# A change to a kernel

A Trainium2 kernel in Tile. Each change is traced through the code before it is run; then its result is given, and at the end why.

## The reference

~~~python
import numpy as np
import jax
import jax.numpy as jnp
def _softmax(x, axis=-1):
    return jax.nn.softmax(x, axis=axis)
def _gelu(x):
    return jax.nn.gelu(x, approximate=True)
def _silu(x):
    return jax.nn.silu(x)
def _sigmoid(x):
    return jax.nn.sigmoid(x)
def _layernorm(x, axis=-1, eps=1e-05):
    m = jnp.mean(x, axis=axis, keepdims=True)
    v = jnp.var(x, axis=axis, keepdims=True)
    return (x - m) / jnp.sqrt(v + eps)
def _scatter_add(tgt, idx, src, axis=0):
    return tgt.at[idx].add(src)
def _segment_sum(src, seg, n):
    return jax.ops.segment_sum(src, seg, n)
kernel_name = 'mk_flamingo_gated_d1_seqx_r2_4541a5'
def setup_inputs(seed: int=0):
    np.random.seed(seed)
    _w = jnp.asarray
    def _rec_inputs():
        import jax
        import jax.numpy as jnp
        _rk = jax.random.key(seed)
        x = 7.22e-05 + 1 * jax.random.normal(jax.random.fold_in(_rk, 1), (32, 224, 512), jnp.float32)
        _lenS = 224 - jax.random.randint(jax.random.fold_in(_rk, 7), (32,), 0, max(1, 224 // 4) + 1, jnp.int32)
        _lenS2 = 750 - jax.random.randint(jax.random.fold_in(_rk, 8), (32,), 0, max(1, 750 // 4) + 1, jnp.int32)
        _ctx_768P = jax.random.normal(jax.random.fold_in(_rk, 11), (32, 16, 384), jnp.float32)
        _ctx_768c = jax.random.dirichlet(jax.random.fold_in(_rk, 511), 0.3 * jnp.ones((16,), jnp.float32), (32, 750))
        _ctx_768t = jnp.einsum('bsk,bkd->bsd', _ctx_768c, _ctx_768P)
        _ctx_768t = _ctx_768t * jax.lax.rsqrt(jnp.mean(jnp.square(_ctx_768t)) + 1e-12) * 0.953939
        ctx_768 = 2.09791e-05 + 1.00001 * (_ctx_768t + 0.3 * jax.random.normal(jax.random.fold_in(_rk, 611), (32, 750, 384), jnp.float32))
        _validS = jnp.arange(224)[None, :] < _lenS[:, None]
        _validS2 = jnp.arange(750)[None, :] < _lenS2[:, None]
        _causal = jnp.tril(jnp.ones((224, 224), dtype=bool))
        mask_BxS_bk0 = jnp.logical_not(jnp.broadcast_to(_validS[:, :], (32, 224)))
        _g = jax.random.normal(jax.random.fold_in(_rk, 9001), (2, 1), jnp.float32)
        _g = jnp.sign(_g) * jnp.maximum(jnp.abs(_g), 1.0) + (_g == 0) * 1.0
        g_xattn = _g[0]
        g_ffn = _g[1]
        return (x, ctx_768, mask_BxS_bk0, g_xattn, g_ffn)
    x, ctx_768, mask_BxS_bk0, g_xattn, g_ffn = _rec_inputs()
    def _L0_xattn_setup():
        import jax, jax.numpy as jnp
        import numpy as np
        NUM_HEADS = 16
        key = jax.random.key(seed)
        k1, k2, k3, k4, k5 = jax.random.split(key, 5)
        B, N, C = (4, 1024, 512)
        N2, Cy = (512, 384)
        x = jax.random.normal(k1, (B, N, C), dtype=jnp.float32)
        y = jax.random.normal(k2, (B, N2, Cy), dtype=jnp.float32)
        pad_mask = jax.random.randint(k3, (B, N), 0, 2).astype(jnp.bool_)
        Wq = jax.random.normal(k4, (C, C), dtype=jnp.float32) * C ** (-0.5)
        Wkv = jax.random.normal(k5, (2 * C, Cy), dtype=jnp.float32) * Cy ** (-0.5)
        return {'x': x, 'y': y, 'pad_mask': pad_mask, 'Wq': Wq, 'Wkv': Wkv}
    _L0_xattn_all = _L0_xattn_setup()
    _L0_xattn_in = {k: v for k, v in _L0_xattn_all.items() if k in ('Wq', 'Wkv')}
    del _L0_xattn_all
    def _L0_ffn_setup():
        import jax, jax.numpy as jnp
        import numpy as np
        EPS = 1e-05
        def rmsnorm(x):
            return x * jax.lax.rsqrt(jnp.mean(x * x, axis=-1, keepdims=True) + EPS)
        def act_quant(x):
            scale = 127.0 / jnp.clip(jnp.max(jnp.abs(x), axis=-1, keepdims=True), 1e-05)
            q = jnp.clip(jnp.round(x * scale), -128.0, 127.0) / scale
            return x + jax.lax.stop_gradient(q - x)
        def weight_quant(w):
            scale = 1.0 / jnp.clip(jnp.mean(jnp.abs(w)), 1e-05)
            q = jnp.clip(jnp.round(w * scale), -1.0, 1.0) / scale
            return w + jax.lax.stop_gradient(q - w)
        def bitlinear(x, w, b):
            xq = act_quant(rmsnorm(x))
            wq = weight_quant(w)
            return jnp.einsum('bsd,fd->bsf', xq, wq) + b
        key = jax.random.key(seed)
        k0, k1, k2 = jax.random.split(key, 3)
        B, S, D, F = (2, 4096, 512, 2048)
        x = jax.random.normal(k0, (B, S, D), dtype=jnp.float32)
        w1 = jax.random.normal(k1, (F, D), dtype=jnp.float32) * (1.0 / np.sqrt(D))
        b1 = jnp.zeros((F,), dtype=jnp.float32)
        w2 = jax.random.normal(k2, (D, F), dtype=jnp.float32) * (1.0 / np.sqrt(F))
        b2 = jnp.zeros((D,), dtype=jnp.float32)
        return {'x': x, 'w1': w1, 'b1': b1, 'w2': w2, 'b2': b2}
    _L0_ffn_all = _L0_ffn_setup()
    _L0_ffn_in = {k: v for k, v in _L0_ffn_all.items() if k in ('w1', 'b1', 'w2', 'b2')}
    del _L0_ffn_all
    return {'x': x, 'ctx_768': ctx_768, 'mask_BxS_bk0': mask_BxS_bk0, 'g_xattn': g_xattn, 'g_ffn': g_ffn, 'L0_xattn_Wq': _L0_xattn_in['Wq'], 'L0_xattn_Wkv': _L0_xattn_in['Wkv'], 'L0_ffn_w1': _L0_ffn_in['w1'], 'L0_ffn_b1': _L0_ffn_in['b1'], 'L0_ffn_w2': _L0_ffn_in['w2'], 'L0_ffn_b2': _L0_ffn_in['b2']}
def reference(x, ctx_768, mask_BxS_bk0, g_xattn, g_ffn, L0_xattn_Wq, L0_xattn_Wkv, L0_ffn_w1, L0_ffn_b1, L0_ffn_w2, L0_ffn_b2):
    import jax
    import jax.numpy as jnp
    def _L0_xattn_ref(x, y, pad_mask, Wq, Wkv):
        import jax, jax.numpy as jnp
        import numpy as np
        NUM_HEADS = 16
        B, N, C = x.shape
        N2 = y.shape[1]
        H = NUM_HEADS
        d = C // H
        scale = d ** (-0.5)
        q = (x @ Wq.T).reshape(B, N, H, d).transpose(0, 2, 1, 3)
        kv = (y @ Wkv.T).reshape(B, N2, 2, H, d).transpose(2, 0, 3, 1, 4)
        k, v = (kv[0], kv[1])
        attn = jnp.einsum('bhnd,bhmd->bhnm', q * scale, k)
        attn = jnp.where(pad_mask[:, None, :, None], attn, jnp.float32(-1000000000.0))
        attn = jax.nn.softmax(attn, axis=-1)
        out = jnp.einsum('bhnm,bhmd->bhnd', attn, v)
        return out.transpose(0, 2, 1, 3).reshape(B, N, C)
    def _L0_ffn_ref(x, w1, b1, w2, b2):
        import jax, jax.numpy as jnp
        import numpy as np
        EPS = 1e-05
        def rmsnorm(x):
            return x * jax.lax.rsqrt(jnp.mean(x * x, axis=-1, keepdims=True) + EPS)
        def act_quant(x):
            scale = 127.0 / jnp.clip(jnp.max(jnp.abs(x), axis=-1, keepdims=True), 1e-05)
            q = jnp.clip(jnp.round(x * scale), -128.0, 127.0) / scale
            return x + jax.lax.stop_gradient(q - x)
        def weight_quant(w):
            scale = 1.0 / jnp.clip(jnp.mean(jnp.abs(w)), 1e-05)
            q = jnp.clip(jnp.round(w * scale), -1.0, 1.0) / scale
            return w + jax.lax.stop_gradient(q - w)
        def bitlinear(x, w, b):
            xq = act_quant(rmsnorm(x))
            wq = weight_quant(w)
            return jnp.einsum('bsd,fd->bsf', xq, wq) + b
        h = bitlinear(x, w1, b1)
        h = jax.nn.gelu(h, approximate=False)
        return bitlinear(h, w2, b2)
    x = x + jnp.tanh(g_xattn[0]) * _L0_xattn_ref(_layernorm(x, axis=-1), ctx_768, mask_BxS_bk0, L0_xattn_Wq, L0_xattn_Wkv)
    x = x + jnp.tanh(g_ffn[0]) * _L0_ffn_ref(_layernorm(x, axis=-1), L0_ffn_w1, L0_ffn_b1, L0_ffn_w2, L0_ffn_b2)
    return x
_drawn_inputs = setup_inputs
def setup_inputs(seed=0):
    import zlib
    import numpy as np
    out = dict(_drawn_inputs(seed))
    spreads = {'L0_ffn_b1': (0.0, 0.1), 'L0_ffn_b2': (0.0, 0.1)}
    factors = {}
    for name, (base, spread) in spreads.items():
        noise = np.random.default_rng([zlib.crc32(name.encode()), seed]).standard_normal(out[name].shape)
        drawn = base * np.exp(spread * noise) if base else spread * noise
        out[name] = jnp.asarray(drawn.astype(out[name].dtype))
    for name, factor in factors.items():
        out[name] = (out[name] * factor).astype(out[name].dtype)
    return out
~~~

## The kernel

This version passes the check below. Parts that the changes do not touch are left out, as marked.

~~~python
from contextlib import ExitStack
import concourse.bass as bass
import concourse.tile as tile
from concourse import mybir
from concourse._compat import with_exitstack
from concourse.masks import make_identity
F32 = mybir.dt.float32
BF16 = mybir.dt.bfloat16
FP8 = mybir.dt.float8e4
I32 = mybir.dt.int32
U8 = mybir.dt.uint8
AF = mybir.ActivationFunctionType
ALU = mybir.AluOpType
AX = mybir.AxisListType
PSUM = bass.MemoryType.PSUM
DRAM = bass.MemoryType.DRAM
EPS = 1e-5
MAGIC = 12582912.0
# ... lines 19 to 35 left out
):
# ... lines 37 to 44 left out
    gp, sp = Ordered(nc.gpsimd), Ordered(nc.sync)
    P = 128
    B, S, D = x.shape
    CY, M = ctxT.shape[1], ctxT.shape[2]
    F = w1T.shape[1]
    NT = B * S
    NQ = 2
    CP = S // NQ
    H, DH = 16, 32
    HG = P // DH
    NG = H // HG
    NKC = 6
    KC = M // NKC
    MH = M // 2
    NDC, NYC, NFC = D // P, CY // P, F // P
    assert NQ * CP == S and NKC * KC == M and KC <= P and NT % P == 0
# ... lines 61 to 67 stand in the diff
    identb = const.tile([P, P], BF16, name="identb")
    nc.vector.tensor_copy(identb, ident)
    ones = const.tile([P, P], F32, name="ones")
    nc.vector.memset(ones, 1.0)
# ... lines 72 to 80 left out
    nc.vector.tensor_scalar(qscale, qscale, DH ** -0.5, None, ALU.mult)
    w1q = wts.tile([P, NDC, F], FP8, name="w1q")
    w2q = wts.tile([P, NFC, D], FP8, name="w2q")
    wmean = const.tile([P, 2], F32, name="wmean")
# ... lines 85 to 90 stand in the diff
        a = pool.tile([P, n], F32, tag=f"{tag}_a", name=f"{tag}_a")[:p]
        m = pool.tile([P, n], F32, tag=f"{tag}_m", name=f"{tag}_m")[:p]
        gp = small[0]
        gp.tensor_scalar(
# ... lines 95 to 97 left out
        for _ in range(3):
# ... lines 99 to 108 left out
    def pool(name, bufs, space=None):
        kw = {} if space is None else {"space": space}
        return es.enter_context(tc.tile_pool(name=name, bufs=bufs, **kw))
    wp = pool("wqkv", 1)
# ... lines 113 to 119 stand in the diff
    accp = pool("acc", 2)
    smp = pool("small", 2)
    op = pool("o", 1)
# ... lines 123 to 128 stand in the diff
    ps_s = pool("ps_s", 1, PSUM)
    ps_m = pool("ps_m", 4, PSUM)
    wq_sb = wp.tile([P, NDC, D], F32, name="wq_sb")
    wkv_sb = wp.tile([P, NYC, 2 * D], F32, name="wkv_sb")
    ones3 = wp.tile([P, P], BF16, name="ones3")
    dve.memset(ones3, 1.0)
    nbs = [wp.tile([CP, NQ, HG, DH], BF16, name=f"nb{i}") for i in range(2)]
    for nb in nbs:
        gp.memset(nb, 0.0)
    b1_sb = wp.tile([P, F], F32, name="b1_sb")
# ... lines 139 to 145 stand in the diff
        y_of[b] = yp.tile([P, NYC, M], F32, tag="y", name=f"y_{b}")
        for i in range(pieces):
            keys = slice(i * M // pieces, (i + 1) * M // pieces)
            sp.dma_start(
                y_of[b][:, :, keys], ctxT[b].rearrange("(c p) m -> p c m", p=P)[:, :, keys]
            )
    def load_x(b):
        x_of[b] = xp.tile([CP, NQ, D], F32, tag="x", name=f"x_{b}")
        sp.dma_start(x_of[b], x[b].rearrange("(t p) d -> p t d", p=CP))
    def load_xT(b):
        xT_of[b] = xtp.tile([P, NDC, S], F32, tag="xT", name=f"xTb_{b}")
# ... lines 157 to 168 left out
    def q_units(b):
# ... lines 170 to 172 left out
        rb = smp.tile([P, S], F32, tag="rb", name=f"rb_{b}")
# ... lines 174 to 179 left out
        def scale():
# ... lines 181 to 183 left out
        def spread():
            if b == 0:
# ... lines 186 to 189 left out
                        start=True, stop=True,
                    )
                act.copy(rb, pr.rearrange("p t n -> p (t n)"))
# ... lines 193 to 199 stand in the diff
                pe.matmul(
                    pq[:, :S], wq_sb[:, c, g * P : (g + 1) * P], xT_of[b][:, c, :],
# ... lines 202 to 208 stand in the diff
        def piece(half):
            pk = ps_m.tile([P, 512], F32, tag="m", name=f"pk_{b}_{g}_{half}")
            for c in range(NYC):
                pe.matmul(
                    pk[:, :MH], wkv_sb[:, c, g * P : (g + 1) * P],
                    y_of[b][:, c, half * MH : (half + 1) * MH],
                    start=(c == 0), stop=(c == NYC - 1),
                )
            act.copy(kT[:, half * MH : (half + 1) * MH], pk[:, :MH])
        return [lambda h=h: piece(h) for h in range(2)]
    def v_piece(b, hv, i, only=None):
        if (b, hv) not in v_of:
            v_of[b, hv] = vp.tile([KC, NKC, D // 2], F32, tag="v", name=f"v_{b}_{hv}")
        v = v_of[b, hv]
        cols = slice(D + hv * D // 2, D + (hv + 1) * D // 2)
        pv = ps_m.tile([P, 2, D // 2], F32, tag="m", name=f"pv_{b}_{hv}_{i}_{only}")
        part = slice(0, 2) if only is None else slice(only, only + 1)
        for a in range(2)[part]:
            kc = 2 * i + a
            for c in range(NYC):
                pe.matmul(
                    pv[:KC, a, :], y_of[b][:, c, kc * KC : (kc + 1) * KC], wkv_sb[:, c, cols],
                    start=(c == 0), stop=(c == NYC - 1),
                )
        to = v[:, 2 * i : 2 * i + 2, :]
        if i % 2:
            dve.tensor_copy(to[:, part], pv[:KC, part])
        else:
            act.copy(to[:, part], pv[:KC, part])
# ... lines 238 to 244 left out
        qT, kT = q_of[b], k_of[b, g]
# ... lines 246 to 267 left out
    def minus_max(n):
        b, g = steps[n]
        nb = nbs[n % 2]
        w = smp.tile([CP, NQ, HG, 3], F32, tag="nm", name=f"nm_{b}_{g}")
        dve.tensor_reduce(
            w[:, :, :, 0].rearrange("p t j -> p j t"),
            mx_of.pop((b, g)).rearrange("p j (t a) -> p j t a", a=2), AX.X, ALU.max, negate=True,
        )
        for i in range(3):
            with nc.allow_low_precision(reason="the three parts add up to the maximum exactly"):
                dve.tensor_reduce(nb[:, :, :, i], w[:, :, :, : i + 1], AX.X, ALU.add)
            if i < 2:
                dve.tensor_reduce(
                    w[:, :, :, i + 1], nb[:, :, :, i : i + 1], AX.X, ALU.add, negate=True
                )
    def turn_max(n):
        b, g = steps[n]
        pn = ps_m.tile([P, NQ, CP], BF16, tag="m", name=f"pn_{b}_{g}")
        for t in range(NQ):
            pe.transpose(
                pn[:, t, :], nbs[n % 2][:, t].rearrange("p j r -> p (j r)"), identb[:CP, :CP]
            )
        nT = smp.tile([P, S], BF16, tag="nT", name=f"nT_{b}_{g}")
        act.copy(nT, pn.rearrange("p t n -> p (t n)"))
        nT_of[b, g] = nT
    def weights(b, g, u):
        qT, kT, nT = q_of[b], k_of[b, g], nT_of[b, g]
# ... lines 295 to 302 left out
        for i in range(2):
            c = 2 * u + i
            for j in range(HG):
                rows = slice(j * DH, (j + 1) * DH)
# ... lines 307 to 313 left out
        p_of[b, g, u] = p
        if u == 0:
            acc_of[b, g] = accp.tile([KC, HG, S], F32, tag="acc", name=f"acc_{b}_{g}")
# ... lines 317 to 323 stand in the diff
        po = ps_m.tile([P, 512], F32, tag="m", name=f"po_{b}_{g}")
        po_of[b, g] = po
        v = v_of[b, g // 2]
        for c in range(NKC):
            for j in range(HG):
                at = ((g % 2) * HG + j) * DH
                pe.matmul(
                    po[j * DH : (j + 1) * DH, :S], v[:, c, at : at + DH],
                    p_of[b, g, c // 2][:, j, c % 2, :],
                    start=(c == 0), stop=(c == NKC - 1),
# ... lines 334 to 371 stand in the diff
        tot = const.tile([P, 2], F32, name="wtot")
        held = {}
        def fetch(which, i, tag):
            wl = hp.tile([P, F // 2], F32, tag="h", name=f"{tag}_{which}_{i}")
# ... lines 376 to 387 left out
        def add_up(which, i):
            wl, _ = held.pop(("wa", which, i))
# ... lines 390 to 392 left out
        def mean():
# ... lines 394 to 399 left out
            dve.tensor_tensor(w127[:, 1:2], w127[:, 1:2], tg[:, 1:2], ALU.mult)
            dve.tensor_scalar(b2g, b2g, tg[:, 1:2], None, ALU.mult)
        def quantise(which, i):
# ... lines 403 to 409 stand in the diff
            def one(n=n, wi=wi):
                if n + 1 < len(every):
                    fetch(*every[n + 1], "wa")
# ... lines 413 to 418 left out
        for n, wi in enumerate(every):
            def two(n=n, wi=wi):
                if n + 1 < len(every):
                    fetch(*every[n + 1], "wb")
# ... lines 423 to 428 stand in the diff
    def quant_scales(s, r, amax, n, tag, unit):
        a = smf.tile([P, n], F32, tag=f"{tag}_am", name=f"{tag}_am")
        c = smf.tile([P, n], F32, tag=f"{tag}_c", name=f"{tag}_c")
# ... lines 432 to 440 left out
        if n == 1:
            small[0].tensor_scalar(c, c, 127.0, r, ALU.mult, ALU.mult)
        else:
# ... lines 444 to 465 stand in the diff
            for t in range(TG):
                dve.bn_stats(st[:, t, :], s["xg"][:, t, :])
                dve.bn_aggr(s["mv"][:, t, :], st[:, t, :])
        def a_rsqrt():
            ve = smf.tile([P, TG], F32, tag="ve2", name=f"ve2_{i}")
            s["nm"] = smf.tile([P, TG], F32, tag="nm2", name=f"nm2_{i}")
            small[0].tensor_scalar(s["nm"], s["mv"][:, :, 0], -1.0, None, ALU.mult)
# ... lines 473 to 483 stand in the diff
        def a_scales(k):
            if k == 0:
                s["sa"] = quant_scales(s, s["r"], s["amax"], TG, "qa", w127[:, 0:1])
# ... lines 487 to 509 stand in the diff
            ph = ps_m.tile([P, 512], F32, tag="m", name=f"ph_{i}_{t}_{f}")
            for k in range(NDC):
                pe.matmul(
# ... lines 513 to 515 left out
            dve.scalar_tensor_tensor(
                s["h", t][:, cols], ph, s["qa"][1][:, t : t + 1], b1_sb[:, cols],
                ALU.mult, ALU.add,
            )
# ... lines 520 to 525 stand in the diff
            act.activation(junk, h, AF.Square, accum_out=s["ssq", t])
        def b_max(t, half):
            cols = slice(half * F // 2, (half + 1) * F // 2)
# ... lines 529 to 532 left out
        def c_scales(t, k):
            if k == 0:
                hmax = smf.tile([P, 1], F32, tag="hmax", name=f"hmax_{i}_{t}")
                dve.tensor_reduce(hmax, s["hm", t], AX.X, ALU.max)
                u = smf.tile([P, 1], F32, tag="u3", name=f"u3_{i}_{t}")
                small[0].tensor_scalar(u, s["ssq", t], 1.0 / F, EPS, ALU.mult, ALU.add)
                r = rsqrt(smf, u, 1, P, "r3")
                s["sb", t] = quant_scales(s, r, hmax, 1, f"qb{t}", w127[:, 1:2])
# ... lines 541 to 550 stand in the diff
        def c_matmul(t, half):
            cols = slice(half * D // 2, (half + 1) * D // 2)
            po = ps_m.tile([P, D // 2], F32, tag="m", name=f"po2_{i}_{t}_{half}")
# ... lines 554 to 558 left out
            dve.scalar_tensor_tensor(o, po, s[f"qb{t}"][1], o, ALU.mult, ALU.add)
        def c_store(t):
            at = (i * TG + t) * P
# ... lines 562 to 573 stand in the diff
            ("round", 2, "grid", 0, 1.1, 0, a_round),
            ("turn", 0, "round", 0, 0, 0, a_turn),
        ]
        parts = [first]
        for t in range(TG):
            part = []
# ... lines 580 to 599 left out
            part.append((f"out{t}", 1, f"c{t}1", 0, 0, 0, lambda t=t: c_store(t)))
            parts.append(part)
# ... lines 602 to 615 stand in the diff
            self.slot = 0
            self.parts = []
            self.next = 0
# ... lines 619 to 651 stand in the diff
                        self.parts += [[self.next, part] for part in ffn_units(self.next)]
                        self.next += 1
                found = next(
# ... lines 655 to 664 left out
                if found is None:
                    break
                (pair, units), unit = found
# ... lines 668 to 686 stand in the diff
            left = {}
# ... lines 688 to 694 stand in the diff
            behind = {
# ... lines 696 to 701 stand in the diff
                for part in self.parts:
# ... lines 703 to 725 stand in the diff
    w_q = wqT.rearrange("(c p) e -> p c e", p=P)
    load_x(0)
    sp.dma_start(wkv_sb[:, :, :P], w_kv[:, :, :P])
# ... lines 729 to 738 left out
    norm, q0 = q_units(0)
    ks = k_units(0, 0) + k_units(0, 1)
    for unit in norm[:2] + ks[:2] + norm[2:]:
# ... lines 742 to 750 left out
    maxima(0, 0, 2)
    minus_max(0)
    dve.tensor_scalar(wkv_sb[:, :, D:], wkv_sb[:, :, D:], tg[:, 0:1], None, ALU.mult)
# ... lines 754 to 765 stand in the diff
        def put(k, us, fn, first=False):
            slots[k].append((us, fn))
            if first:
                quick.append(fn)
        def put_values(*ks):
            if v_left:
# ... lines 772 to 816 stand in the diff
            for unit in early:
                unit()
            if wunits:
# ... lines 820 to 833 stand in the diff
):
    import numpy as np
# ... lines 836 to 838 left out
    B, S, D = x.shape
# ... lines 840 to 856 left out
    for name, a in ins.items():
        a = np.ascontiguousarray(a)
        arrays[f"in_{name}"] = a
        args.append(
            nc.dram_tensor(f"in_{name}", a.shape, mybir.dt.from_np(a.dtype), kind="ExternalInput").ap()
        )
    args.append(nc.dram_tensor("out", (B * S, D), F32, kind="ExternalOutput").ap())
# ... lines 864 to 867 left out
~~~

## The check

Each version is built for the chip and then run in the instruction-level simulator with its race detector on. The run must end, and the outputs must be finite and agree with the reference within bounds. A version can fail by a data race, a semaphore race, a deadlock, NaN or inf, wrong values, a read of memory that it has not written, or a refusal by the build. The simulator fills memory that was never written with NaN and refuses most reads of bytes that still belong to an earlier tile. Tile gives a tile its slot at its first write; tiles of one tag take their slots in the order in which the code first writes them, while other ready work may be reordered; a deadlock over slots is found when the kernel is built.

## Change 1, to the kernel above

~~~diff
--- before.py
+++ after.py
@@ -61,7 +61,7 @@
     const = ctx.enter_context(tc.tile_pool(name="const", bufs=1))
     wts = ctx.enter_context(tc.tile_pool(name="wts", bufs=1))
     dram = ctx.enter_context(tc.tile_pool(name="dram", bufs=1, space=DRAM))
-    x1_d = dram.tile([NT, D], F32, name="x1_d")
+    o_d = dram.tile([NT, D], F32, name="o_d")
     r_d = dram.tile([B, S], F32, name="r_d")
     ident = const.tile([P, P], F32, name="ident")
     make_identity(nc, ident)
@@ -85,6 +85,7 @@
     wscale = const.tile([P, 2], F32, name="wscale")
     magic = const.tile([P, 1], F32, name="magic")
     nc.vector.memset(magic, -MAGIC)
+    warm = const.tile([P, 1], F32, name="warm")
     small = [gp]
     def rsqrt(pool, v, n, p, tag):
         y = pool.tile([P, n], F32, tag=f"{tag}_y", name=f"{tag}_y")[:p]
@@ -113,7 +114,7 @@
     yp = pool("y", 2)
     vp = pool("v", 3)
     kp = pool("k", 3)
-    xp = pool("x", 3)
+    xp = pool("x", 2)
     xtp = pool("xT", 1)
     qp = pool("q", 2)
     pp = pool("p", 4)
@@ -123,6 +124,7 @@
     HB, XG = 2, 2
     hp = pool("h", HB)
     xgp = pool("xg", XG)
+    ogp = pool("og", 1)
     smf = pool("smallf", 3)
     fp = pool("f", 1)
     htp = pool("hT", 2)
@@ -139,7 +141,7 @@
     b2g = wp.tile([P, D], F32, name="b2g")
     w127 = wp.tile([P, 2], F32, name="w127")
     x_of, y_of, xT_of, q_of, k_of, v_of = {}, {}, {}, {}, {}, {}
-    mx_of, nT_of, p_of, acc_of, po_of = {}, {}, {}, {}, {}
+    mx_of, nT_of, p_of, acc_of, po_of, yo_of = {}, {}, {}, {}, {}, {}
     steps = [(b, g) for b in range(B) for g in range(NG)]
     N = len(steps)
     def load_y(b, pieces=1):
@@ -193,7 +195,9 @@
                 return
             with nc.allow_non_contiguous_dma(reason="one number of each token"):
                 sp.dma_start(r_d[b].rearrange("(t p) -> p t", p=CP), ve)
-            sp.dma_start(rb, r_d[b].partition_broadcast(P))
+        def take():
+            if b:
+                sp.dma_start(rb, r_d[b].partition_broadcast(P))
         def q_piece(g):
             pq = ps_m.tile([P, 512], F32, tag="m", name=f"pq_{b}_{g}")
             for c in range(NDC):
@@ -202,7 +206,7 @@
                     start=(c == 0), stop=(c == NDC - 1),
                 )
             dve.tensor_tensor(qT[:, g, :], pq[:, :S], rb, ALU.mult)
-        return [stats, scale, spread], [lambda g=g: q_piece(g) for g in range(NG)]
+        return [stats, scale, spread, take], [lambda g=g: q_piece(g) for g in range(NG)]
     def k_units(b, g):
         kT = kp.tile([P, M], F32, tag="kT", name=f"kT_{b}_{g}")
         k_of[b, g] = kT
@@ -317,7 +321,7 @@
         acc = acc_of[b, g]
         if u == 0:
             gp.tensor_tensor(acc, p[:, :, 0, :], p[:, :, 1, :], ALU.add)
-        else:
+        elif (b, g, u) != (*steps[-1], 2):
             for i in range(2):
                 gp.tensor_tensor(acc, acc, p[:, :, i, :], ALU.add)
     def values(b, g):
@@ -334,38 +338,35 @@
                 )
     def sums(b, g):
         po, acc = po_of[b, g], acc_of.pop((b, g))
+        parts = [acc]
+        if (b, g) == steps[-1]:
+            parts += [p_of[b, g, 2][:, :, i, :] for i in range(2)]
+        for i, part in enumerate(parts):
+            for j in range(HG):
+                pe.matmul(
+                    po[j * DH : (j + 1) * DH, S : 2 * S], ones[:KC, :DH], part[:, j, :],
+                    start=(i == 0), stop=(i == len(parts) - 1),
+                )
+        oT = op.tile([P, 2, S // DH, DH], F32, tag="oT", name=f"oT_{b}_{g}")
+        dve.transpose(oT.rearrange("p a c d -> p (a c d)"), po[:, : 2 * S])
+        rd = op.tile([P, S // DH], F32, tag="rd", name=f"rd_{b}_{g}")
+        dve.reciprocal(rd, oT[:, 1, :, 0])
+        po_of[b, g] = oT, rd
+    def finish(b, g):
+        oT, rd = po_of.pop((b, g))
+        yo = op.tile([P, S // DH, DH], F32, tag="yo", name=f"yo_{b}_{g}")
+        gp.tensor_tensor(
+            yo, oT[:, 0], rd.unsqueeze(2).to_broadcast([P, S // DH, DH]), ALU.mult
+        )
+        yo_of[b, g] = yo
+    def store(b, g):
+        yo = yo_of.pop((b, g))
         for j in range(HG):
-            pe.matmul(
-                po[j * DH : (j + 1) * DH, S : 2 * S], ones[:KC, :DH], acc[:, j, :],
-                start=True, stop=True,
-            )
-        oT = op.tile([P, 2 * S], F32, tag="oT", name=f"oT_{b}_{g}")
-        act.copy(oT, po[:, : 2 * S])
-        po_of[b, g] = oT
-    def finish(b, g):
-        oT = po_of.pop((b, g))
-        pyt = ps_m.tile([P, 2, NQ, P], F32, tag="m", name=f"pyt_{b}_{g}")
-        for a in range(2):
-            for t in range(NQ):
-                at = a * S + t * CP
-                pe.transpose(pyt[:CP, a, t, :], oT[:, at : at + CP], ident)
-        rd = smp.tile([CP, NQ, HG], F32, tag="rd", name=f"rd_{b}_{g}")
-        dve.reciprocal(
-            rd, pyt[:CP, 1].rearrange("p t (j d) -> p t j d", j=HG)[:, :, :, 0]
-        )
-        yo = op.tile([CP, NQ, P], F32, tag="yo", name=f"yo_{b}_{g}")
-        dve.tensor_tensor(
-            yo.rearrange("p t (j d) -> p t j d", j=HG),
-            pyt[:CP, 0].rearrange("p t (j d) -> p t j d", j=HG),
-            rd.unsqueeze(3).to_broadcast([CP, NQ, HG, DH]),
-            ALU.mult,
-        )
-        cols = slice(g * P, (g + 1) * P)
-        gp.tensor_tensor(x_of[b][:, :, cols], x_of[b][:, :, cols], yo, ALU.add)
-    def store(b):
-        sp.dma_start(
-            x1_d[b * S : (b + 1) * S, :].rearrange("(t p) d -> p t d", p=CP), x_of[b]
-        )
+            cols = slice(g * P + j * DH, g * P + (j + 1) * DH)
+            sp.dma_start(
+                o_d[b * S : (b + 1) * S, cols].rearrange("(c r) d -> r c d", r=DH),
+                yo[j * DH : (j + 1) * DH],
+            )
     def weight_units():
         NW = 8
         parts = const.tile([P, 2, NW], F32, name="wparts")
@@ -403,7 +404,7 @@
             wl, to = held.pop(("wb", which, i))
             dve.tensor_scalar(wl, wl, wscale[:, which : which + 1], 1.0, ALU.mult, ALU.min)
             dve.tensor_scalar(wl, wl, -1.0, MAGIC, ALU.max, ALU.add)
-            dve.tensor_scalar(to, wl, -MAGIC, None, ALU.add, saturate=False)
+            act.activation(to, wl, AF.Identity, bias=magic, saturate=False)
         every = [(w, i) for w in range(2) for i in range(NW)]
         units = [lambda: fetch(*every[0], "wa")]
         for n, wi in enumerate(every):
@@ -423,6 +424,7 @@
                 quantise(*wi)
             units.append(two)
         return units
+    draining = []
     NTI = NT // P
     TG = 2
     NF = NTI // TG
@@ -444,22 +446,32 @@
             small[0].tensor_scalar(c, c, 127.0, None, ALU.mult)
             small[0].tensor_tensor(c, c, r, ALU.mult)
         small[0].tensor_scalar(a, a, unit, None, ALU.mult)
+    def rounded(to, of):
+        if small[0] is dve:
+            dve.tensor_scalar(to, of, -MAGIC, None, ALU.add)
+        else:
+            act.activation(to, of, AF.Identity, bias=magic)
     def ffn_units(i):
         s = {}
         rows = slice(i * TG * P, (i + 1) * TG * P)
         def a_load():
-            s["xg"] = xgp.tile([P, TG, D], F32, tag="xg", name=f"xg_{i}")
+            if i >= NF - 2:
+                both = yp.tile([P, NYC * M], F32, tag="y", name=f"xo_{i}")
+                both = both[:, : 2 * TG * D].rearrange("p (a t d) -> p a t d", a=2, t=TG)
+                s["xg"], s["og"] = both[:, 0], both[:, 1]
+            else:
+                s["xg"] = xgp.tile([P, TG, D], F32, tag="xg", name=f"xg_{i}")
+                s["og"] = ogp.tile([P, TG, D], F32, tag="og", name=f"og_{i}")
+            sp.dma_start(
+                s["xg"],
+                x.rearrange("b s d -> (b s) d")[rows, :].rearrange("(t p) d -> p t d", p=P),
+            )
             if i < NF - 1:
-                sp.dma_start(s["xg"], x1_d[rows, :].rearrange("(t p) d -> p t d", p=P))
-                return
-            at = rows.start
-            while at < rows.stop:
-                (q, p), (t, to) = divmod(at, CP), divmod(at - rows.start, P)
-                n = min(CP - p, P - to)
-                sp.dma_start(
-                    s["xg"][to : to + n, t, :], x_of[q // NQ][p : p + n, q % NQ, :]
-                )
-                at += n
+                a_fetch()
+        def a_fetch():
+            sp.dma_start(s["og"], o_d[rows, :].rearrange("(t p) d -> p t d", p=P))
+        def a_add():
+            small[0].tensor_tensor(s["xg"], s["xg"], s.pop("og"), ALU.add)
         def a_stats():
             st = smf.tile([P, TG, 6], F32, tag="st2", name=f"st2_{i}")
             s["mv"] = smf.tile([P, TG, 2], F32, tag="mv2", name=f"mv2_{i}")
@@ -473,11 +485,18 @@
             small[0].tensor_scalar(ve, s["mv"][:, :, 1], 1.0 + EPS, EPS * EPS, ALU.mult, ALU.add)
             s["r"] = rsqrt(smf, ve, TG, P, "r2")
         def a_norm():
-            s["xc"] = fp.tile([P, TG, D], F32, tag="xc", name=f"xc_{i}")
+            if i < NF - 2:
+                s["xc"] = fp.tile([P, TG, D], F32, tag="xc", name=f"xc_{i}")
+            else:
+                both = vp.tile([P, NKC * D // 2], F32, tag="v", name=f"xc_{i}")
+                s["xc"] = both[:, : TG * D].rearrange("p (t d) -> p t d", t=TG)
+                s["xq"] = both[:, TG * D :].bitcast(BF16).rearrange("p (t d) -> p t d", t=TG)
             for t in range(TG):
-                act.activation(
-                    s["xc"][:, t, :], s["xg"][:, t, :], AF.Identity, bias=s["nm"][:, t : t + 1]
-                )
+                to, of, by = s["xc"][:, t, :], s["xg"][:, t, :], s["nm"][:, t : t + 1]
+                if small[0] is dve:
+                    dve.tensor_scalar(to, of, by, None, ALU.add)
+                else:
+                    act.activation(to, of, AF.Identity, bias=by)
         def a_max():
             s["amax"] = smf.tile([P, TG], F32, tag="amax2", name=f"amax2_{i}")
             dve.tensor_reduce(s["amax"], s["xc"], AX.X, ALU.max, apply_absolute_value=True)
@@ -487,23 +506,33 @@
             next(s["sa"], None)
         def a_grid():
             for t in range(TG):
-                gp.tensor_scalar(
+                small[0].tensor_scalar(
                     s["xc"][:, t, :], s["xc"][:, t, :], s["qa"][0][:, t : t + 1], MAGIC,
                     ALU.mult, ALU.add,
                 )
         def a_bias():
             for t in range(TG):
-                gp.tensor_tensor(s["xg"][:, t, :], s["xg"][:, t, :], b2g, ALU.add)
+                small[0].tensor_tensor(s["xg"][:, t, :], s["xg"][:, t, :], b2g, ALU.add)
         def a_round():
-            s["xq"] = fp.tile([P, TG, D], BF16, tag="xq", name=f"xq_{i}")
-            act.activation(s["xq"], s["xc"], AF.Identity, bias=magic)
+            if i < NF - 2:
+                s["xq"] = fp.tile([P, TG, D], BF16, tag="xq", name=f"xq_{i}")
+            rounded(s["xq"], s["xc"])
         def a_turn():
-            s["xT"] = fp.tile([P, TG, NDC, P], BF16, tag="xT", name=f"xT_{i}")
+            if i < NF - 2:
+                s["xT"] = fp.tile([P, TG, NDC, P], BF16, tag="xT", name=f"xT_{i}")
+            else:
+                kT = kp.tile([P, M], F32, tag="kT", name=f"xT_{i}")[:, : TG * D // 2]
+                s["xT"] = kT.bitcast(BF16).rearrange("p (t c n) -> p t c n", t=TG, c=NDC)
             for t in range(TG):
                 sp.dma_start_transpose(s["xT"][:, t], s["xq"][:, t, :])
         def b_matmul(t, f):
             if f == 0:
-                s["h", t] = hp.tile([P, F], F32, tag="h", name=f"h_{i}_{t}")
+                if i == NF - 2:
+                    s["h", t] = (
+                        wq_sb.rearrange("p c e -> p (c e)"), wkv_sb.rearrange("p c e -> p (c e)")
+                    )[t][:, :F]
+                else:
+                    s["h", t] = hp.tile([P, F], F32, tag="h", name=f"h_{i}_{t}")
                 s["ssq", t] = smf.tile([P, 1], F32, tag="ssq", name=f"ssq_{i}_{t}")
                 s["hm", t] = smf.tile([P, 2], F32, tag="hm", name=f"hm_{i}_{t}")
             cols = slice(f * 512, (f + 1) * 512)
@@ -520,6 +549,8 @@
         def b_gelu(t):
             h = s["h", t]
             act.activation(h, h, AF.Gelu)
+            if not draining:
+                act.activation(warm, magic, AF.Exp)
         def b_square(t):
             h = s["h", t]
             junk = fp.tile([P, F], BF16, tag="junk", name=f"junk_{i}_{t}")
@@ -541,10 +572,13 @@
             next(s["sb", t], None)
         def c_grid(t):
             h = s["h", t]
-            gp.tensor_scalar(h, h, s[f"qb{t}"][0], MAGIC, ALU.mult, ALU.add)
+            small[0].tensor_scalar(h, h, s[f"qb{t}"][0], MAGIC, ALU.mult, ALU.add)
         def c_round(t):
-            s["hq", t] = fp.tile([P, F], BF16, tag="hq", name=f"hq_{i}_{t}")
-            act.activation(s["hq", t], s.pop(("h", t)), AF.Identity, bias=magic)
+            if i < NF - 2:
+                s["hq", t] = fp.tile([P, F], BF16, tag="hq", name=f"hq_{i}_{t}")
+            else:
+                s["hq", t] = xp.tile([P, F], BF16, tag="x", name=f"hq_{i}_{t}")
+            rounded(s["hq", t], s.pop(("h", t)))
         def c_turn(t):
             s["hT", t] = htp.tile([P, NFC, P], BF16, tag="hT", name=f"hT_{i}_{t}")
             sp.dma_start_transpose(s["hT", t], s.pop(("hq", t)))
@@ -562,12 +596,17 @@
             sp.dma_start(out[at : at + P, :], s["xg"][:, t, :])
         first = [
             ("load", 0, None, 0, 0, 0, a_load),
-            ("stats", 4, "load", 0, 0, 1.6, a_stats),
+            ("add", 3, "load", 0, 0, 0, a_add),
+        ]
+        if i == NF - 1:
+            first[1:] = [("fetch", 0, "load", 0, 0, 0, a_fetch), ("add", 0, "fetch", 0, 0, 0, a_add)]
+        first += [
+            ("stats", 2, "add", 0, 0, 1.6, a_stats),
             ("rsqrt", 1, "stats", 0, 0, 0, a_rsqrt),
             ("norm", 2, "rsqrt", 0, 1.2, 0, a_norm),
             ("max", 1, "norm", 0, 0, 1.1, a_max),
             ("sa0", 1, "max", 0, 0, 0, lambda: a_scales(0)),
-            ("sa1", 1, "sa0", 0, 0, 0.2, lambda: a_scales(1)),
+            ("sa1", 2, "sa0", 0, 0, 0.2, lambda: a_scales(1)),
             ("sa2", 1, "sa1", 0, 0, 0, lambda: a_scales(2)),
             ("grid", 0, "sa2", 0, 0, 0, a_grid),
             ("bias", 1, "grid", 0, 0, 0, a_bias),
@@ -602,14 +641,31 @@
         return parts
     ORDER_ONLY = "b", "c"
     TAKES_US = {
-        "load": [("SP", 3.0)], "stats": [("DVE", 1.7)], "rsqrt": [("DVE", 2.6)],
-        "norm": [("ACT", 1.4)], "max": [("DVE", 1.2)], "sa0": [("DVE", 0.4)],
-        "sa1": [("DVE", 0.2)], "sa2": [("DVE", 0.4)], "grid": [("POOL", 1.4)],
-        "bias": [("POOL", 2.5)], "round": [("ACT", 1.2)], "turn": [("SP", 2.7)],
-        "b": [("PE", 0.9), ("DVE", 0.75)], "gelu": [("ACT", 1.9)], "square": [("ACT", 2.1)],
-        "hm": [("DVE", 1.2)], "sb0": [("DVE", 0.2), ("DVE", 1.8)], "sb1": [("DVE", 0.2)],
-        "sb2": [("DVE", 0.4)], "cgrid": [("POOL", 2.0)], "cround": [("ACT", 2.0)],
-        "cturn": [("SP", 2.3)], "c": [("PE", 1.75), ("DVE", 0.5)], "out": [("SP", 2.0)],
+        "load": [[("SP", 2.7)]], "fetch": [[("SP", 4.9)]],
+        "add": [[("DVE", 1.2)], [("POOL", 2.4)]], "stats": [[("DVE", 1.7)]],
+        "rsqrt": [[("DVE", 2.6)], [("POOL", 3.2)]],
+        "norm": [[("ACT", 1.4)], [("DVE", 1.0)]], "max": [[("DVE", 1.2)]],
+        "sa0": [[("DVE", 0.4)], [("POOL", 0.5)]], "sa1": [[("DVE", 0.2)]],
+        "sa2": [[("DVE", 0.5)], [("POOL", 0.8)]], "grid": [[("DVE", 1.0)], [("POOL", 1.4)]],
+        "bias": [[("POOL", 2.5)], [("DVE", 1.3)]], "round": [[("ACT", 1.2)], [("DVE", 0.9)]],
+        "turn": [[("SP", 2.6)]], "b": [[("PE", 0.9), ("DVE", 0.75)]],
+        "gelu": [[("ACT", 1.95)]], "square": [[("ACT", 2.1)]], "hm": [[("DVE", 1.2)]],
+        "sb0": [[("DVE", 2.7)], [("DVE", 0.2), ("POOL", 3.3)]], "sb1": [[("DVE", 0.2)]],
+        "sb2": [[("DVE", 0.4)], [("POOL", 0.6)]], "cgrid": [[("DVE", 1.7)], [("POOL", 2.0)]],
+        "cround": [[("ACT", 2.0)], [("DVE", 1.8)]], "cturn": [[("SP", 3.8)]],
+        "c": [[("PE", 1.75), ("DVE", 0.5)]], "out": [[("SP", 2.0)]],
+        "top": [[("PE", 0.3), ("ACT", 0.4)]],
+        "w": [[("PE", 1.1), ("ACT", 1.7)]],
+        "val": [[("PE", 2.9), ("DVE", 0.9)]], "vlast": [[("PE", 4.0), ("DVE", 0.9)]],
+        "fin": [[("POOL", 0.6)]], "sto": [[("SP", 3.6)]],
+    }
+    QUEUE_US = {"sto": 1.9, "turn": 1.9, "cturn": 1.5, "load": 0.5, "fetch": 0.5, "out": 0.4}
+    LAST = {
+        name: [(NF, at) for at in after.split()]
+        for name, after in {
+            "w0": "top", "w1": "w0", "w2": "w1", "val": "", "fin0": "val", "sto0": "fin0",
+            "vlast": "w2 val", "fin1": "vlast fin0", "sto1": "fin1 sto0",
+        }.items()
     }
     class Ffn:
         def __init__(self):
@@ -619,33 +675,42 @@
             self.at = {}
         def behind(self, pair, name):
             before = {
-                "load": [(pair - XG, f"out{TG - 1}")],
+                "load": [(pair - XG, f"out{TG - 1}"), (pair - 1, "add")],
+                "fetch": [(NF, "sto1")],
                 "norm": [(pair - 1, "round")],
                 "round": [(pair - 1, "turn")],
                 "turn": [(pair - 1, f"b{TG - 1}3")],
             }
+            if pair >= NF - 2:
+                before = {"fetch": before["fetch"]}
             if name[-1].isdigit():
                 t = int(name[len(name.rstrip("0123456789"))])
                 (p1, t1), (ph, th) = (divmod(pair * TG + t - n, TG) for n in (1, HB))
                 before = {
-                    f"b{t}0": [(pair, "turn"), (ph, f"cround{th}"), (p1, f"b{t1}3")],
+                    f"b{t}0": [(pair, "turn")]
+                    + [(ph - (pair == NF - 1), f"cround{th}")] * (pair != NF - 2),
                     f"square{t}": [(p1, f"square{t1}")],
                     f"sb{t}0": [(pair, f"hm{t}0"), (pair, f"hm{t}1"), (p1, f"sb{t1}2")],
-                    f"cround{t}": [(p1, f"cturn{t1}")],
+                    f"cround{t}": [(p1, f"cturn{t1}")] if pair < NF - 2
+                    else [(NF - 2, f"cturn{t}")] * (pair == NF - 1),
+                    f"gelu{t}": [(NF, "w2")] * len(draining),
                     f"cturn{t}": [(ph, f"c{th}1")],
                     f"c{t}0": [(pair, "bias")],
                 }
+            if pair == NF:
+                before = LAST
             return [at for at in before.get(name, []) if at[0] >= 0]
         def ready(self, pair, unit):
             name, lag, after = unit[:3]
+            lag = lag if not draining else 0
             if after is not None:
                 at = self.at.get((pair, after))
                 if at is None or self.slot < at + lag:
                     return False
             return all(at in self.at for at in self.behind(pair, name))
         def fill(self, rooms, stored, newest=False):
-            rooms = list(rooms)
-            rooms[0] += self.late(stored)
+            rooms, some = list(rooms), False
+            rooms[0] += self.late(stored, 0 if rooms[0] >= 0.3 else 2)
             while True:
                 if self.next < NF and (self.next + 1) * TG * P <= stored * S:
                     if len(self.parts) <= 2 * TG:
@@ -668,19 +733,22 @@
                 units.remove(unit)
                 self.at[pair, unit[0]] = self.slot
                 unit[6]()
+                some |= unit[3] > 0
                 rooms = [room - us for us, room in zip(unit[3:6], rooms)]
                 self.parts = [p for p in self.parts if p[1]]
             self.slot += 1
-        def late(self, stored):
+            return some
+        def late(self, stored, more):
             ready = stored * S // P - TG * self.next + sum(p[1][-1][0][:3] == "out" for p in self.parts)
-            return 0.3 * max(0, ready - LATE)
-        def drain(self):
-            small[0] = dve
-            free = dict.fromkeys(("PE", "ACT", "DVE", "POOL", "SP"), 0.0)
+            return 0.3 * max(0, ready - (LATE if stored < B - 8 else 3) - more)
+        def drain(self, more):
+            draining.append(True)
+            free = {"PE": 0.0, "ACT": 0.0, "DVE": 4.3, "POOL": 5.0, "SP": 0.0}
             end = {}
             def takes(name):
                 kind = name.rstrip("0123456789")
-                return TAKES_US.get(kind + name[-1]) or TAKES_US[kind]
+                return TAKES_US.get(kind) or TAKES_US[kind + name[-1]]
+            self.parts.insert(0, [NF, more])
             while self.next < NF:
                 self.parts += [[self.next, part] for part in ffn_units(self.next)]
                 self.next += 1
@@ -688,7 +756,7 @@
             def rank(at):
                 if at not in left:
                     left[at] = 0.0
-                    left[at] = sum(us for _, us in takes(at[1])) + max(
+                    left[at] = sum(us for _, us in takes(at[1])[0]) + max(
                         (rank(x) for x in behind if at in behind[x]), default=0.0
                     )
                 return left[at]
@@ -696,6 +764,16 @@
                 (pair, u[0]): [(pair, u[2] or "")] + self.behind(pair, u[0])
                 for pair, units in self.parts for u in units
             }
+            def course(at, way):
+                t = max(
+                    [end.get(x, 0.0) for x in behind[at]
+                     if x[1].rstrip("0123456789") not in ORDER_ONLY or x[1][:-1] != at[1][:-1]],
+                    default=0.0,
+                )
+                t = begin = max(t, free[way[0][0]])
+                for engine, us in way:
+                    t = max(t, free[engine]) + us
+                return begin, t
             while self.parts:
                 self.slot += 10
                 found = []
@@ -703,23 +781,22 @@
                     for unit in part[1]:
                         if self.ready(part[0], unit):
                             at = part[0], unit[0]
-                            since = max(
-                                [end.get(x, 0.0) for x in behind[at]
-                                 if x[1].rstrip("0123456789") not in ORDER_ONLY
-                                 or x[1][:-1] != at[1][:-1]], default=0.0,
+                            way = min(
+                                takes(unit[0]), key=lambda way: course(at, way)[1]
+                                + 1.0 * sum(us for engine, us in way if engine == "DVE"),
                             )
-                            since = max(since, free[takes(unit[0])[0][0]])
-                            found.append((since, -rank(at), part, unit))
-                soon = min(f[0] for f in found) + 1.0
-                at, _, part, unit = min((f for f in found if f[0] <= soon), key=lambda f: f[1])
+                            found.append((course(at, way)[0], -rank(at), part, unit, way))
+                soon = min(f[0] for f in found) + 2
+                t, _, part, unit, way = min((f for f in found if f[0] <= soon), key=lambda f: f[1])
                 part[1].remove(unit)
                 self.at[part[0], unit[0]] = self.slot
+                small[0] = {"DVE": dve, "POOL": gp}.get(way[-1][0], act)
                 unit[6]()
-                for engine, us in takes(unit[0]):
-                    at = max(at, free[engine])
-                    free[engine] = at + (0.1 if engine == "SP" else us)
-                    at += us
-                end[part[0], unit[0]] = at
+                for engine, us in way:
+                    t = max(t, free[engine])
+                    free[engine] = t + (QUEUE_US[unit[0].rstrip("0123456789")] if engine == "SP" else us)
+                    t += us
+                end[part[0], unit[0]] = t
                 self.parts = [p for p in self.parts if p[1]]
             return end
     w_kv = wkvT.rearrange("(c p) e -> p c e", p=P)
@@ -754,12 +831,12 @@
     ffn = Ffn()
     wunits = weight_units()
     LATE = 3
-    PE_ROOM = 2.7, 2.2
+    PE_ROOM = 2.5, 1.9
     v_left = [(b, hv, i) for b in range(B) for hv in range(2) for i in range(NKC // 2)]
     V_MORE = {0: 2, 2: 1, 3: 1, 4: 1}
-    for n in range(N + 1):
-        b, g = steps[n] if n < N else (B, 0)
-        nxt = steps[n + 1] if n + 1 < N else None
+    for n in range(N - 1):
+        b, g = steps[n]
+        nxt = steps[n + 1]
         last = steps[n - 1] if 0 < n else None
         slots = [[] for _ in range(6)]
         quick = []
@@ -772,45 +849,45 @@
                 at = v_left.pop(0)
                 for i, k in enumerate(ks):
                     put(k, 2.7 / len(ks), lambda i=i: v_piece(*at, i if len(ks) > 1 else None))
-        if n < N:
-            put(0, 0.2, lambda: turn_max(n), first=True)
+        put(0, 0.2, lambda: turn_max(n), first=True)
         if last:
             put(2, 2.7, lambda: (values(*last), sums(*last)), first=True)
-            put(4, 0.5, lambda: finish(*last), first=True)
-            if last[1] == NG - 1 and last[0] < B - 1:
-                put(5, 0.0, lambda: store(last[0]), first=True)
+            put(4, 0.0, lambda: store(*last), first=True)
         if n + 2 < N:
             ks = k_units(*steps[n + 2])
             put(0, 1.9, ks[0])
             put(1, 1.9, ks[1])
-        if n < N and g == 2 and b + 2 < B:
+        if g == 2 and b + 2 < B:
             put(0, 0.0, lambda: (load_y(b + 2), load_x(b + 2)))
         if n in V_MORE:
             put_values(V_MORE[n])
         if n < 2:
-            put(4, 1.5, q0[n + 2])
-        if n < N and g < 2:
-            put_values(3, 4)
-        if n < N:
-            put_values(5)
-        more = b + 1 < B and n < N
+            put(5, 1.5, q0[n + 2])
+        lent = v_left[0] if v_left else None
+        put_values(4)
+        whole = slots[4][-1][1] if lent else None
+        if g < 2:
+            put_values(3, 5)
+        more = b + 1 < B
         if more and g == 0:
             norm, qs = q_units(b + 1)
             put(0, 0.0, norm[0], first=True)
             put(2, 0.0, norm[1], first=True)
             put(4, 0.0, norm[2], first=True)
+            put(5, 0.0, norm[3], first=True)
         if more and g == 1:
             put(5, 0.0, lambda: load_xT(b + 1))
         if more and g > 1:
             put(3, 1.5, qs[2 * g - 4])
-            put(4, 1.5, qs[2 * g - 3])
+            put(5, 1.5, qs[2 * g - 3])
         for k in range(6):
             if k % 2 == 0:
-                if nxt:
-                    maxima(*nxt, k // 2)
-            elif n < N:
+                maxima(*nxt, k // 2)
+            else:
+                if k == 3 and last:
+                    finish(*last)
                 weights(b, g, k // 2)
-            if k == 4 and nxt:
+            if k == 4:
                 minus_max(n + 1)
             used = sum(us for us, _ in slots[k])
             early = [unit for us, unit in slots[k] if unit in quick]
@@ -820,14 +897,31 @@
                 if k in (1, 3, 5):
                     wunits.pop(0)()
             else:
-                ffn.fill(
+                some = ffn.fill(
                     (PE_ROOM[k % 2] - used, (1.1, 2.2)[k % 2], 1.7),
                     (n - (k < 5)) // NG if n else 0,
                 )
+                if k == 0 and not some and lent is not None:
+                    v_piece(*lent, 0)
+                    slots[4] = [
+                        (1.35, lambda: v_piece(*lent, 1)) if unit is whole else (us, unit)
+                        for us, unit in slots[4]
+                    ]
             for us, unit in slots[k]:
                 if unit not in quick:
                     unit()
-    ffn.drain()
+    last = steps[-2:]
+    ffn.drain(
+        [("top", 0, None, 0, 0, 0, lambda: turn_max(N - 1))]
+        + [(f"w{u}", 0, None, 0, 0, 0, lambda u=u: weights(*last[1], u)) for u in range(3)]
+        + [
+            (name, 0, None, 0, 0, 0, lambda do=do, at=at: [f(*at) for f in do])
+            for name, at, *do in (
+                ("val", last[0], values, sums), ("fin0", last[0], finish), ("sto0", last[0], store),
+                ("vlast", last[1], values, sums), ("fin1", last[1], finish), ("sto1", last[1], store),
+            )
+        ]
+    )
 def kernel(
     x, ctx_768, mask_BxS_bk0, g_xattn, g_ffn, L0_xattn_Wq, L0_xattn_Wkv,
     L0_ffn_w1, L0_ffn_b1, L0_ffn_w2, L0_ffn_b2,
~~~

### Trace

1. The diff in order.
- `x1_d` becomes `o_d`. `warm` [P,1] is added, `xp` goes from 3 to 2 slots, and `ogp` (1 slot) and `yo_of` are added.
- `spread` loses the `rb` broadcast, which moves to a fourth unit, `take`.
- The last `acc` add is dropped, and `sums` adds those two parts on the PE.
- `sums` now uses a DVE block transpose, and `finish` a gpsimd multiply. `store` writes columns of `o_d`.
- `quantise` rounds on ACT with `saturate=False`.
- FFN units: `a_load`, `a_fetch` and `a_add` replace the load of `x1_d`. The last two pairs borrow tags y, v, kT and x, and pair 26 also borrows `wq_sb` and `wkv_sb`.
- `small[0]` chooses the engine, and `b_gelu` writes `warm`.
- `TAKES_US`, `LAST`, `behind` and `drain` change. The main loop stops at N-2, its tail becomes drain units, and a value piece can be split early.

2. Sizes: S=224, NT=7168, NF=28, N=128, KC=125. Space: `xp` gives back 4096 bytes and `ogp` takes 2·512·4=4096. `yo` falls from 1024 to 896 bytes, `rd` moves pools, and `warm` is a few bytes. Growth is negligible.

3. Does the new attention output land on the right token? `po` partition j·32+d, column a·224+c·32+r, passes through 32×32 block transposes, which is the form of transpose the Trainium skill gives VectorE. It lands at `oT[j*32+r, a, c, d]`. `rd` reads `oT[:, 1, :, 0]`, the sum for that token. `yo[j*32+r, c, d]` goes to row c·32+r, since `"(c r) d -> r c d"` with r=32. Columns g·128+j·32 match. gpsimd reads only SBUF here and DVE has one PSUM input, so the operands are legal.

4. Does `start=(i == 0)` in `sums` hurt `values`? It clears has_written bits of the bank in that quadrant, but data stays and the value columns are complete by then. For the last step, parts 2 and 3 find the bits of S:2S set and add. The skipped `acc` add is exactly (31,3,2), so nothing is counted twice.

5. `op` has one slot per tag. In a middle trip, `sums` runs at k=2 (early), `finish` before `weights` at k=3, `store` at k=4. Each old `oT` and `yo` has its reader in the code before the next first write.

6. Does `rb` arrive before use? At g=0, `spread` is at k=4 and `take` at k=5. The q pieces come at g≥2. For b=0, `act.copy(rb, ...)` writes it and `take` does nothing.

7. Is `o_d` written before it is read? Batch b's last store is at n=4b+4, k=4, early. `stored` becomes b+1 at that n only for k=5. Pair 26 ends at row 6912 ≤ 31·224=6944, so its load cannot precede n=124, k=5. Pair 27 needs stored=32, which the loop never reaches. Its `fetch` waits in `behind` for `(NF, "sto1")`. Closed.

8. Value pieces: 127 trips at k=4, 64 trips with g<2 and four from `V_MORE` make 195, at least 192. At n=0, pieces 0, 1 and 2 are issued, which `values(steps[0])` at n=1 needs. For the slot of v tile q, tile q+3 starts at piece 3q+9. At n=2q+2 the pieces reach at most 3q+8, so it starts at n=2q+3, after the last read. An early split at k=0 of n=2q+3 also follows it. The replaced entry in `slots[4]` leaves exactly the other half.

9. Borrowed tiles.
- y: 2250 floats hold 2·2·512=2048.
- v: 1536 floats hold 1024 plus 512 seen as 1024 BF16.
- kT: 750 floats hold 512.
- x: 4096 bytes hold 2048 BF16.
- `wq_sb` has 2048 columns, and 2048 of 3072 are taken from `wkv_sb`.

Pair 26 loads at n=124, k=5 at the earliest. Lags put add at (125,2), stats at (125,4), norm at (126,1). The v slot it takes was last read by step 123 at n=124. Both kT takings come in the drain, after weights of steps 125 and 126. y_30 is finished by then, and y_31 serves only pair 27. `wkv_sb` is borrowed only in the drain, after every k and v piece. `hq` of pair 27 waits for `cturn` of pair 26 with the same t.

10. Can the drain deadlock over `p`? `pp` has 4 slots: three for step 126 and one for w0. w1 needs one that `val` releases, yet `LAST` gives `val` no tie to w1. The order is computed: top (PE 0.3, end 0.7), then w0 begins at 0.7 and ends at 3.5, with PE free at 1.8. Pair 27's `load` is ready with begin 0, so `soon` is 0+2. `val` begins at 1.8 and fits; w1 at 3.5 does not. `val` outranks the load because its chain leads through `sto1` and `fetch`. So `val` is issued before w1.

11. Can `vlast` precede `fin0`, with one `oT` slot? `vlast` outranks it (about 5.5 against 4.2 above `sto1`). After `val`, DVE ends at 5.6, so `fin0` begins near 5.6. w1 begins at 4.7 and w2 near 7.5, putting `vlast` near 10.3, which requires `soon` above 8.3. `fin0` is eligible from `soon` near 3.6, and only w1 and w2 outrank it among these. It goes first. `sto0` likewise outranks `fin1`, which takes the single `yo` slot.

12. Drain lookups: `"w0"` gives kind `w`, `"vlast"` is present, and `"sa0"`/`"sb00"` use the last digit. For ACT ways `small[0]` becomes `act`, and `a_norm` and `rounded` then take their ACT branch. sb0's second way ends in POOL, and its input `hmax` is SBUF.

13. `act.activation(warm, magic, AF.Exp)` reads a memset tile, yields 0, and `warm` is never read. The ACT rounding computes wl−MAGIC in fp32, giving −1, 0 or 1, exact in FP8. Whether ACT accepts `saturate=False` is not decided by any printed line.

14. No failure was followed to an end. The riskiest new access is pair 27's read of `o_d`, closed by `"fetch": [(NF, "sto1")]`. Next are the single-slot tags in the drain, closed by the computed order. What remains open is the unprinted builder acceptance and the left-out `weights` lines. A pass is forecast.

Verdict before the run: it passes the check (chance of passing: 77 in 100).

### Result

The version passed the check. It also gave the right result on a Trainium2 chip.

## Why change 1 passed

A near version produced NaN or inf:

~~~text
NonfiniteError: o_d_63 has 24576 nan elements, 18.75%
~~~

From that version to this one (the hunks that bear on the fault; 8 others are left out):

~~~diff
--- before.py
+++ after.py
@@ -425,5 +425,4 @@
             units.append(two)
         return units
-    LISTED = N - 4
     draining = []
     NTI = NT // P
@@ -656,79 +655,17 @@
         "cround": [[("ACT", 2.0)], [("DVE", 1.8)]], "cturn": [[("SP", 3.8)]],
         "c": [[("PE", 1.75), ("DVE", 0.5)]], "out": [[("SP", 2.0)]],
-        "top": [[("PE", 0.3), ("ACT", 0.4)]], "nb": [[("DVE", 1.3)]],
-        "sm": [[("PE", 1.1), ("DVE", 2.3)]],
-        "w0": [[("PE", 1.1), ("ACT", 1.7), ("POOL", 2.1)]],
-        "w1": [[("PE", 1.1), ("ACT", 1.7), ("POOL", 4.2)]],
-        "w2": [[("PE", 1.1), ("ACT", 1.7), ("POOL", 4.2)]],
-        "wlast": [[("PE", 1.1), ("ACT", 1.7)]],
-        "k": [[("PE", 2.0), ("ACT", 0.5)]], "v": [[("PE", 2.8), ("ACT", 0.6)]],
+        "top": [[("PE", 0.3), ("ACT", 0.4)]],
+        "w": [[("PE", 1.1), ("ACT", 1.7)]],
         "val": [[("PE", 2.9), ("DVE", 0.9)]], "vlast": [[("PE", 4.0), ("DVE", 0.9)]],
         "fin": [[("POOL", 0.6)]], "sto": [[("SP", 3.6)]],
     }
-    BANKS = "sm", "w", "wlast"
     QUEUE_US = {"sto": 1.9, "turn": 1.9, "cturn": 1.5, "load": 0.5, "fetch": 0.5, "out": 0.4}
-    def last_units():
-        units, after = {}, {}
-        def unit(n, name, waits, *do):
-            units.setdefault(n, []).append(
-                (name, 0, None, 0, 0, 0, lambda: [f() for f in do])
-            )
-            after[NF + n, name] = [(NF + m, at) for m, at in waits]
-        vs = v_left[:]
-        v_left.clear()
-        for i, at in enumerate(vs):
-            unit(LISTED, f"v{i}", [(LISTED, f"v{i - 1}")][: i], lambda at=at: v_piece(*at))
-        all_v = [(LISTED, f"v{i}") for i in range(len(vs))]
-        kept = {
-            hv: [(LISTED, f"v{i}") for i, at in enumerate(vs) if at[:2] == (B - 1, hv)]
-            for hv in range(2)
-        }
-        for n in range(LISTED, N):
-            at, was = steps[n], steps[n - 1]
-            tail = n == N - 1
-            if n + 2 < N:
-                for i, do in enumerate(k_units(*steps[n + 2])):
-                    unit(n + 2, f"k{i}", [(n + 2, f"k{i - 1}")] * i + [(n - 1, "w2")], do)
-            unit(n, "top", [(n, "nb")], lambda n=n: turn_max(n))
-            for u in range(3):
-                if not tail:
-                    unit(
-                        n + 1, f"sm{u}", [(n, f"w{u - 1}") if u else (n - 1, "w2"), (n + 1, "k1")],
-                        lambda n=n, u=u: maxima(*steps[n + 1], u),
-                    )
-                first = [(n + 1, f"sm{u}")] if not tail else [(n, f"w{u - 1}")] * (u > 0)
-                first += [(n, "top")] + [(n - 1, "val")] * (u > 0)
-                unit(
-                    n, f"w{u}" if not tail or u < 2 else "wlast", first,
-                    lambda at=at, u=u: weights(*at, u), *[ended] * (tail and u == 2),
-                )
-            if not tail:
-                unit(n + 1, "nb", [(n + 1, "sm2")], lambda n=n: minus_max(n + 1))
-            for m in (n - 1, n)[: 1 + tail]:
-                on = steps[m]
-                name = "vlast" if m == N - 1 else "val"
-                unit(
-                    m, name,
-                    [(m, "w2" if m < N - 1 else "wlast"), (m - 1, "fin")]
-                    + kept[on[1] // 2] * (on[0] == B - 1),
-                    lambda on=on: values(*on), lambda on=on: sums(*on),
-                )
-                unit(m, "fin", [(m, name), (m - 1, "sto")], lambda on=on: finish(*on))
-                unit(m, "sto", [(m, "fin")], lambda on=on: store(*on))
-        free_y = [(NF + N - 1, "k1")] + [(NF + m, at) for m, at in all_v]
-        after.update({
-            (NF - 1, "load"): free_y, (NF - 1, "fetch"): [(NF + N - 1, "sto")],
-            (NF - 2, "norm"): [(NF + LISTED - 1, "val")] + free_y,
-            (NF - 1, "norm"): [(NF + N - 3, "val")] + free_y,
-            (NF - 2, "turn"): [(NF + N - 3, "w2")] + free_y,
-            (NF - 1, "turn"): [(NF + N - 2, "w2"), (NF - 2, "turn")],
-            (NF - 2, "b10"): free_y,
-        })
-        known = {(NF + n, u[0]) for n in units for u in units[n]}
-        return units, {
-            at: [x for x in waits if x[0] < NF or x in known] for at, waits in after.items()
-        }
-    def ended():
-        draining.append(True)
+    LAST = {
+        name: [(NF, at) for at in after.split()]
+        for name, after in {
+            "w0": "top", "w1": "w0", "w2": "w1", "val": "", "fin0": "val", "sto0": "fin0",
+            "vlast": "w2 val", "fin1": "vlast fin0", "sto1": "fin1 sto0",
+        }.items()
+    }
     class Ffn:
         def __init__(self):
@@ -746,5 +683,5 @@
             }
             if pair >= NF - 2:
-                before = {}
+                before = {"fetch": before["fetch"]}
             if name[-1].isdigit():
                 t = int(name[len(name.rstrip("0123456789"))])
@@ -903,5 +835,5 @@
     v_left = [(b, hv, i) for b in range(B) for hv in range(2) for i in range(NKC // 2)]
     V_MORE = {0: 2, 2: 1, 3: 1, 4: 1}
-    for n in range(LISTED):
+    for n in range(N - 1):
         b, g = steps[n]
         nxt = steps[n + 1]
~~~

The passing run rests most on `o_d`: pair 26's `a_load` calls `a_fetch` at once, and `behind` empties its `"load"` waits for `pair >= NF - 2`. Only the order in which the code issues the instructions puts the stores first.

The loop `for n in range(N - 1)` keeps trip 124. There `put(4, 0.0, lambda: store(*last), first=True)` stores step 123, batch 30's last head group. The limit `(n - (k < 5)) // NG` becomes 31 only afterwards, at k=5. Pair 26 needs 27·256 = 6912 rows, and 31·224 = 6944.

In the near version `for n in range(LISTED)`, with `LISTED = N - 4` = 124, ended after trip 123. Step 123's `"sto"` became a drain unit. Its `after` table made `(NF - 1, "fetch")` wait for the last store, but has no entry for `(NF - 2, "load")`.

The message fits exactly. 24576 at 18.75% means 131072 elements, a [256, 512] load. Pair 26 covers rows 6656 to 6911, of which 192 belong to batch 30, and 192·128 is 24576: one group's columns, never written. The message names `o_d_63` but not the pair; the counts do. The rule comes from the check: unwritten memory is NaN, and a load issued before its store has nothing to wait for.

The trace in hindsight. The forecast was right. Step 7 decided it: 6912 against 6944, and stored = 31 only at k=5, after the store at k=4.

Step 8, "so it starts at n=2q+3", is false for q=0: after trip 3 there are 4+2+3 = 9 pieces, so piece 9 starts at n=4.

Step 11, "requires `soon` above 8.3" and "`soon` near 3.6", are false: `soon` is the least begin plus 2, so the values are 10.3 and 5.6; the begins are 8.3 and 3.6.

Steps 10 and 11 left out unfinished units of earlier pairs, so their order was partly a guess. The pass settles the slot doubts for this schedule and `saturate=False` on ACT.

To carry over. When steps move from an unrolled loop into a scheduled tail, list every load of the DRAM scratch and check that each store it covers is issued earlier, by loop order or by a listed wait.
